# A change to a kernel

A Trainium2 kernel in raw Bass. Each change is traced through the code before it is run; then its result is given, and at the end why.

## The inputs

From the reference program:

~~~python
kernel_name = 'mk_adaln_ffn_d2_seqx_r4_24f8ba'
~~~

The reference program's inputs, by name, type and shape:

~~~text
x: float32 [64, 64, 1024]
itok_B_0_15: int32 [64]
itok_B_3_7: int32 [64]
L0_cond_weights: float32 [16, 64, 64]
L0_ffn_W_base: float32 [1024, 1024]
L0_ffn_b_base: float32 [1024]
L0_ffn_W_gate: float32 [8, 1024]
L0_ffn_A: float32 [8, 16, 1024]
L0_ffn_B: float32 [8, 1024, 16]
L1_cond_weight: float32 [8, 1024, 1024]
L1_ffn_A: float32 [8, 16, 1024]
L1_ffn_B: float32 [8, 1024, 16]
L1_ffn_Wr: float32 [8, 1024]
L1_ffn_br: float32 [8]
~~~

## The kernel

This version passes the check below. Parts that the changes do not touch are left out, as marked.

~~~python
from contextlib import ExitStack
import concourse.bass as bass
from concourse import mybir
F32 = mybir.dt.float32
F32R = mybir.dt.float32r
I32 = mybir.dt.int32
U32 = mybir.dt.uint32
ALU = mybir.AluOpType
ACT = mybir.ActivationFunctionType
AX = mybir.AxisListType
P = 128
SAMPLES = 64
CH = 64
D = 1024
KC = D // P
TOKENS = SAMPLES * CH
T = 512
ROUNDS = TOKENS // T
TILES = T // P
PER = T // CH
CONDS = 16
EXPERTS = 8
RANK = 16
HR = EXPERTS * RANK
HG = HR + EXPERTS
L1_SCALE = 16.0
UNITS = EXPERTS * KC
STAGE = KC
# ... lines 29 to 34 stand in the diff
            return ctx.enter_context(nc.sbuf_tensor(name, shape, dt))
        def ps(name):
            return ctx.enter_context(nc.psum_tensor(name, [P, T], F32))
        def sem(name):
            return ctx.enter_context(nc.semaphore(name))
        w_hi = sb("w_hi", [P, KC, D], F32R)
        with nc.sbuf_tensor("w_raw", [P, KC, D], F32) as w_raw:
            pass
        w_lo = sb("w_lo", [P, KC, D], F32R)
        with nc.sbuf_tensor("g_raw", [P, KC, 2, HG], F32) as g_raw:
            pass
        g_hl = sb("g_hl", [P, KC, 2, HG], F32R)
        b0_hi = sb("b0_hi", [P, D], F32R)
        with nc.sbuf_tensor("b0_raw", [P, D], F32) as b0_raw:
            pass
        b0_lo = sb("b0_lo", [P, D], F32R)
        b1_hi = sb("b1_hi", [P, D], F32R)
        with nc.sbuf_tensor("b1_raw", [P, D], F32) as b1_raw:
            pass
        b1_lo = sb("b1_lo", [P, D], F32R)
        yT = sb("yT", [P, 2, KC, T], F32R)
        x_rows = sb("x_rows", [P, TILES, D], F32)
        with nc.sbuf_tensor("stage", [P, STAGE, D], F32) as stage:
            pass
        xT = sb("xT", [P, 4, HALF, T], F32)
        with nc.sbuf_tensor("ag1_raw", [P, KC, HG], F32) as ag1_raw:
            pass
        x1T = sb("x1T", [P, 2, KC, 2, CH], F32R)
        adapter = sb("adapter", [P, SLOTS, KC, 2, HG], F32R)
        hwT = sb("hwT", [P, 2, T], F32R)
        lwT = sb("lwT", [P, 2, T], F32R)
        wc = sb("wc", [P, TILES, P], F32)
        identity = sb("identity", [P, P], F32)
        hg = sb("hg", [P, TILES, HG], F32)
        lg = sb("lg", [P, TILES, HG], F32)
        rows = sb("rows", [P, TILES, HR], F32)
        low_hi = sb("low_hi", [P, HG], F32)
        low_lo = sb("low_lo", [P, HG], F32)
        bias_cols = sb("bias_cols", [P, KC], F32)
        br_rows = sb("br_rows", [P, EXPERTS], F32)
# ... lines 75 to 83 left out
        top_d = sb("top_d", [P, TILES, 2], F32)
        top_exp = sb("top_exp", [P, TILES, 2], F32)
# ... lines 86 to 91 left out
        logits1 = sb("logits1", [P, TILES, EXPERTS], F32)
        max1 = sb("max1", [P, TILES], F32)
        below1 = sb("below1", [P, TILES, EXPERTS], F32)
        exp1 = sb("exp1", [P, TILES, EXPERTS], F32)
        sum1 = sb("sum1", [P, TILES], F32)
        inv1 = sb("inv1", [P, TILES], F32)
        inv16 = sb("inv16", [P, TILES], F32)
        score = sb("score", [P, TILES, EXPERTS], F32)
        scratch = x_rows[0:1, 0, :]
        EE = EXPERTS * EXPERTS
        asks = scratch[:, 0:EXPERTS * SAMPLES].rearrange("p (e s) -> p e s", e=EXPERTS)
        lower = scratch[:, 512:512 + EE].rearrange("p (e j) -> p e j", e=EXPERTS)
        pairs = scratch[:, 576:576 + EE].rearrange("p (j e) -> p j e", j=EXPERTS)
# ... lines 105 to 110 left out
        base_ps = [ps(f"base_ps{n}") for n in range(4)]
        mix_ps = [ps(f"mix_ps{n}") for n in range(2)]
        low_ps = ps("low_ps")
        out_ps = ps("out_ps")
        hg_banks = [mix_ps[0], mix_ps[1], low_ps, out_ps]
        low_banks = [low_ps, out_ps]
        ids_landed = sem("ids_landed")
        small_landed = sem("small_landed")
# ... lines 119 to 123 left out
        folded_stored = [sem(f"folded_stored{p}") for p in range(2)]
        plan_step = sem("plan_step")
        const_set = sem("const_set")
        expert_no_set = sem("expert_no_set")
# ... lines 128 to 133 stand in the diff
        wc_landed = sem("wc_landed")
        xT_landed = [sem(f"xT_landed{h}") for h in range(4)]
        stored = [sem(f"stored{h}") for h in range(4)]
        adapter_landed = [sem(f"adapter_landed{s}") for s in range(SLOTS)]
# ... lines 138 to 142 left out
        route_step = sem("route_step")
        top_exp_done = sem("top_exp_done")
        hwT_done = sem("hwT_done")
        hwT_hi_done = sem("hwT_hi_done")
        hwT_lo_done = sem("hwT_lo_done")
        main_done = sem("main_done")
        x1_done = sem("x1_done")
# ... lines 150 to 153 left out
        lg_done = sem("lg_done")
        score_step = sem("score_step")
        exp1_done = sem("exp1_done")
        lwT_done = sem("lwT_done")
        lwT_hi_done = sem("lwT_hi_done")
        lwT_lo_done = sem("lwT_lo_done")
        out_done = sem("out_done")
        final_done = sem("final_done")
# ... lines 162 to 169 stand in the diff
            return 2 * per * q + (per * r + n)
        def every_other(q, r, per):
            return per * q + (per * (r // 2) + per)
        def adapters_in_use(eng):
            eng.wait_ge(plan_step, PLAN_STEPS)
            return eng.value_load(plan[0:1, EXPERTS:EXPERTS + 1], min_val=2, max_val=EXPERTS)
        def adapter_at(eng, n):
            return eng.value_load(plan[0:1, bass.ds(n, 1)], min_val=0, max_val=EXPERTS - 1)
        def first_adapter(eng):
            eng.wait_ge(ids_landed, 16)
            return eng.value_load(ids[0:1, SAMPLES:SAMPLES + 1], min_val=0, max_val=EXPERTS - 1)
        def chunk(r, n):
            return xT[:, (2 * r + n // HALF) % 4, n % HALF, :]
# ... lines 183 to 186 left out
        def _(sp):
            def load_unit(e, c):
                sp.dma_start(stage[:, c, :], w1[bass.ds(KC * e + c, 1), :, :].rearrange("a p n -> (a p) n")
                             ).then_inc(unit_landed[c], 16)
            def load_x(q, r):
                for t in range(TILES):
                    sp.dma_start(x_rows[:, t, :], x[bass.ds(at(q, r, TILES, t), 1), :, :].rearrange("a p n -> (a p) n")
                                 ).then_inc(x_landed, 16)
            def load_wc(q, r):
                for i in range(PER):
                    no = sp.value_load(ids[0:1, bass.ds(at(q, r, PER, i), 1)], min_val=0, max_val=CONDS - 1)
                    half = slice((i % 2) * CH, (i % 2 + 1) * CH)
                    sp.dma_start(wc[half, i // 2, half], w_cond[bass.ds(no, 1), :, :].rearrange("a p n -> (a p) n")
                                 ).then_inc(wc_landed, 16)
            def load_w(k, half, many=1):
                cols = slice(half * T, (half + 1) * T)
                sp.dma_start(w_raw[:, k:k + many, cols], w0[:, k:k + many, cols]
                             ).then_inc(w_landed[k if half == 0 else KC + k // 2], 16)
            def load_xT(q, r, p):
                h = half_of(r, p)
# ... lines 207 to 218 stand in the diff
                    load_x(q, r + 1)
                    load_wc(q, r + 1)
                if l0:
                    load_xT(q, r, 0)
                    load_xT(q, r, 1)
                if l1:
                    for pair in range(4):
                        store_out(q, r - 1, pair)
            sp.dma_start(ids[:, SAMPLES:], adapter_ids).then_inc(ids_landed, 16)
            sp.dma_start(ag1_raw[:, :, :].rearrange("p k n -> p (k n)"), ag1).then_inc(ag1_landed, 16)
# ... lines 229 to 249 stand in the diff
            sp.dma_start(b1_raw[:, :], b1).then_inc(b_landed[1], 16)
            for p in range(2):
                sp.wait_ge(folded_stored[p], 16 * total)
            iteration(0, 0, l1=False)
            with sp.Fori(0, (ROUNDS - 2) // 2) as q:
# ... lines 255 to 263 stand in the diff
                pe.matmul(dst, st_hi, mv_lo, start=start, stop=False, skip_group_check=True)
                pe.matmul(dst, st_lo, mv_hi, start=False, stop=False, skip_group_check=True)
                return pe.matmul(dst, st_hi, mv_hi, start=False, stop=stop, skip_group_check=True)
            def fold(n):
                for c in range(KC):
                    pe.wait_ge(unit_landed[c], 16 * n + 16)
                    pe.wait_ge(unit_copied, KC * n + c + 1)
                    for oc in range(KC):
                        mm = pe.matmul(base_ps[c % BANKS][:, 0:HG], stage[:, c, oc * P:(oc + 1) * P],
                                       ag1_raw[:, oc, :], start=(oc == 0), stop=(oc == KC - 1))
                    mm.then_inc(unit_done, 1)
            def mix(q, r, k):
                if k == 0:
                    pe.wait_ge(x_landed, at(q, r, 16 * TILES, 16 * TILES))
                    pe.wait_ge(wc_landed, at(q, r, 16 * PER, 16 * PER))
                if k >= 2:
                    pe.wait_ge(yT_lo_done, at(q, r, KC, k - 1))
                for t in range(TILES):
                    mm = pe.matmul(mix_ps[k % 2][:, t * P:(t + 1) * P], x_rows[:, t, k * P:(k + 1) * P], wc[:, t, :],
                                   start=True, stop=True, skip_group_check=True)
                mm.then_inc(yT_done, 1)
            def gates(q, r):
                for t in range(TILES):
                    tile = slice(t * P, (t + 1) * P)
                    if t >= 2 and (r >= 1 or not isinstance(q, int)):
                        pe.wait_ge(final_done, at(q, r - 2, KC, 2 * KC - 1 + t - 2))
                    for k in range(KC):
                        if t == 0 and k in (0, KC - 1):
                            pe.wait_ge(yT_lo_done, at(q, r, KC, KC - 1 if k == 0 else KC))
                        pe.matmul(hg_banks[t][:, 0:2 * HG], yT[:, 0, k, tile], g_hl[:, k, :, :].rearrange("p h n -> p (h n)"),
                                  start=(k == 0), stop=False, skip_group_check=True)
# ... lines 295 to 321 stand in the diff
                                   start=(k == 0), stop=(k == KC - 1))
                mm.then_inc(low_done, 1)
            def turn_hw(q, r):
                pe.wait_ge(route_step, at(q, r, ROUTE_STEPS, ROUTE_STEPS))
# ... lines 326 to 353 stand in the diff
                        make_low(q, r - 1, k, low_banks)
                    if k == 5:
                        turn_hw(q, r)
# ... lines 357 to 385 stand in the diff
            pe.wait_ge(side_lo, SIDES)
# ... lines 387 to 401 stand in the diff
            act.dma_start(br_rows[:, :], br.partition_broadcast(P)).then_inc(small_landed, 16)
            act.dma_start(bias_cols[:, :], bias).then_inc(small_landed, 16)
            act.wait_ge(const_set, 5)
            act.activation(one_col[:, :], identity[:, 0:1], ACT.Exp)
            def take_unit(n, c, again):
                act.wait_ge(unit_done, KC * n + c + 1 + STAGE)
                if again:
                    act.wait_ge(folded_stored[c // HALF], 16 * n)
                if again or c >= 4:
                    act.wait_ge(folded_lo, KC * n + c - 3)
                act.copy(adapter[:, 0, c, 0, :], base_ps[c % BANKS][:, 0:HG])
                act.copy(hg[:, c % 4, :], base_ps[c % BANKS][:, 0:HG]).then_inc(unit_copied, 1)
            def take_adapter(n, e, again):
                for p in range(2):
                    half = slice(p * HALF, (p + 1) * HALF)
                    for c in range(p * HALF, (p + 1) * HALF):
                        take_unit(n, c, again)
                    act.wait_ge(folded_lo, KC * n + (p + 1) * HALF)
                    act.dma_start(folded[bass.ds(e, 1), :, half, :, :].rearrange("a p k h n -> (a p) k h n").bitcast(F32),
                                  adapter[:, 0, half, :, :].bitcast(F32)).then_inc(folded_stored[p], 16)
            def yT_high(q, r, k):
# ... lines 423 to 456 stand in the diff
            e = first_adapter(act)
            take_adapter(0, e, False)
            total = adapters_in_use(act)
            with act.Fori(1, total) as n:
                e = adapter_at(act, n)
                take_adapter(n, e, True)
            for k in range(KC):
                yT_high(0, 0, k)
            iteration(0, 0, l1=False)
            with act.Fori(0, (ROUNDS - 2) // 2) as q:
# ... lines 467 to 473 stand in the diff
                last = dve.memset(expert_no[:, e:e + 1], float(e))
            last.then_inc(expert_no_set, 1)
            dve.memset(max1[:, :], 0.0).then_inc(low_done, PER)
            dve.memset(inv16[:, :], 0.0).then_inc(final_done, KC)
            dve.memset(top_inv[:, :], 0.0).then_inc(unit_done, STAGE)
            dve.memset(inv1[:, :], 0.0).then_inc(unit_copied, BANKS)
            for h in range(4):
                dve.memset(sum1[:, h:h + 1], 0.0).then_inc(stored[h], 32)
# ... lines 482 to 484 left out
            over_e = [1, EXPERTS, EXPERTS]
            e_rows = expert_no[0:1, :].unsqueeze(2).to_broadcast(over_e)
            e_cols = expert_no[0:1, :].unsqueeze(1).to_broadcast(over_e)
# ... lines 488 to 490 left out
            plan_after(dve.tensor_tensor(asks[:, :, :], ids_f[:, :].unsqueeze(1).to_broadcast([1, EXPERTS, SAMPLES]),
                                         expert_no[0:1, :].unsqueeze(2).to_broadcast([1, EXPERTS, SAMPLES]),
                                         ALU.is_equal), 2)
            plan_after(dve.reduce_max(used[:, :], asks[:, :, :], AX.X), 3)
            plan_after(dve.tensor_scalar(not_first[:, :], expert_no[0:1, :], ids_f[:, 0:1], None,
                                         ALU.not_equal), 4)
            plan_after(dve.tensor_tensor(used[:, :], used[:, :], not_first[:, :], ALU.mult), 5)
            plan_after(dve.tensor_tensor(lower[:, :, :], e_cols, e_rows, ALU.is_le), 6)
            plan_after(dve.tensor_tensor(lower[:, :, :], lower[:, :, :],
                                         used[:, :].unsqueeze(1).to_broadcast(over_e), ALU.mult), 7)
            plan_after(dve.reduce_sum(used_before[:, :], lower[:, :, :], AX.X), 8)
            plan_after(dve.tensor_tensor(used_no[:, :], used[:, :], expert_no[0:1, :], ALU.mult), 9)
# ... lines 503 to 510 left out
            def split(hi, lo, raw, landed, n):
                dve.wait_ge(landed, 16)
                dve.tensor_copy(hi, raw).then_inc(side_hi, 1)
                dve.wait_ge(side_hi, n + 1)
                dve.tensor_tensor(lo, raw, hi, ALU.subtract).then_inc(side_lo, 1)
# ... lines 516 to 523 left out
            def x1T_low(q, r, i):
                for p in range(2):
                    dve.wait_ge(x1T_hi_done, at(q, r, 2 * PER, 2 * i + p + 1))
                    half = slice(p * HALF, (p + 1) * HALF)
                    dve.tensor_tensor(x1T[:, i % 2, half, 1, :], xT[:, half_of(r, p), :, i * CH:(i + 1) * CH],
                                      x1T[:, i % 2, half, 0, :], ALU.subtract).then_inc(x1T_lo_done, 1)
            def routing(q, r):
                def after(n):
                    dve.wait_ge(route_step, at(q, r, ROUTE_STEPS, n))
                def step(instruction):
                    instruction.then_inc(route_step, 1)
                over = [P, TILES, EXPERTS]
                dve.wait_ge(hg_copied, at(q, r, TILES, TILES))
                step(dve.reduce_max(max0[:, :], hg[:, :, HR:HG], AX.X))
                for t in range(TILES):
                    step(dve.max(top8[:, t, :], hg[:, t, HR:HG]))
                after(5)
                step(dve.tensor_tensor(top_d[:, :, :], top8[:, :, 0:2],
                                       max0[:, :].unsqueeze(2).to_broadcast([P, TILES, 2]), ALU.subtract))
                for t in range(TILES):
                    step(dve.max_index(top_at[:, t, :], top8[:, t, :], hg[:, t, HR:HG]))
# ... lines 545 to 547 left out
                step(dve.tensor_tensor(route_a[:, :, :], expert_no[:, :].unsqueeze(1).to_broadcast(over),
                                       top_no[:, :, 0:1].to_broadcast(over), ALU.is_equal))
                step(dve.tensor_tensor(route_b[:, :, :], expert_no[:, :].unsqueeze(1).to_broadcast(over),
                                       top_no[:, :, 1:2].to_broadcast(over), ALU.is_equal))
                dve.wait_ge(top_exp_done, at(q, r, 1, 1))
                step(dve.reduce_sum(top_sum[:, :], top_exp[:, :, :], AX.X))
                after(14)
                step(dve.reciprocal(top_inv[:, :], top_sum[:, :]))
                after(15)
                step(dve.tensor_tensor(top_w[:, :, :], top_exp[:, :, :],
                                       top_inv[:, :].unsqueeze(2).to_broadcast([P, TILES, 2]), ALU.mult))
                after(16)
                step(dve.tensor_tensor(route_a[:, :, :], route_a[:, :, :], top_w[:, :, 0:1].to_broadcast(over), ALU.mult))
                step(dve.tensor_tensor(route_b[:, :, :], route_b[:, :, :], top_w[:, :, 1:2].to_broadcast(over), ALU.mult))
                after(18)
                step(dve.tensor_tensor(route[:, :, :], route_a[:, :, :], route_b[:, :, :], ALU.add))
                after(19)
                step(dve.tensor_tensor(rows[:, :, :].rearrange("p t (e k) -> p t e k", k=RANK),
# ... lines 566 to 573 stand in the diff
                    half = slice(part * CH, (part + 1) * CH)
                    dve.reduce_sum(name[mine, :], bank[half, 0:2 * HG].rearrange("p (h n) -> p n h", h=2), AX.X
                                   ).then_inc(halves_summed, 1)
                dve.wait_ge(halves_summed, at(q, r, 2 * PER, 2 * i + 2))
# ... lines 578 to 625 stand in the diff
                copy_hg(q, r, 1)
                if l1:
                    x1T_low(q, r - 1, 1)
                copy_hg(q, r, 2)
                copy_hg(q, r, 3)
                routing(q, r)
                if l1:
                    for i in range(2, PER):
                        x1T_low(q, r - 1, i)
                        sum_low(q, r - 1, i - 2)
                hwT_low(q, r)
                if l1:
                    sum_low(q, r - 1, PER - 2)
# ... lines 639 to 645 stand in the diff
                    yT_low(q, r + 1, 0)
                    yT_low(q, r + 1, 1)
                if l1:
                    lwT_low(q, r - 1)
                for k in range(2, KC):
# ... lines 651 to 668 stand in the diff
                      HALF1 + k // 2)
            split(b1_hi[:, :], b1_lo[:, :], b1_raw[:, :], b_landed[1], SIDES - 1)
            dve.wait_ge(const_set, 5)
            dve.wait_ge(small_landed, 48)
            iteration(0, 0, l1=False)
# ... lines 674 to 692 stand in the diff
            pool.memset(wc[:, :, :], 0.0).then_inc(const_set, 2)
            pool.wait_ge(const_set, 3)
            pool.affine_select(out=identity[:, :], in_=identity[:, :], compare_op=ALU.not_equal, fill=1.0,
                               base=0, pattern=[[-1, P]], channel_multiplier=1).then_inc(const_set, 2)
            def low_of_adapter(n):
                for c in range(KC):
                    pool.wait_ge(unit_copied, KC * n + c + 1 + BANKS)
                    pool.tensor_tensor(adapter[:, 0, c, 1, :], hg[:, c % 4, :], adapter[:, 0, c, 0, :], ALU.subtract
# ... lines 701 to 705 left out
            def load_adapter(q, r, i):
                e = pool.value_load(ids[0:1, bass.ds(at(q, r, PER, SAMPLES + i), 1)], min_val=0, max_val=EXPERTS - 1)
                if i >= SLOTS:
                    pool.wait_ge(low_done, at(q, r, PER, PER + i - SLOTS + 1))
                elif r >= 1 or not isinstance(q, int):
                    pool.wait_ge(low_done, at(q, r - 1, PER, PER + (7, 8, 6)[i]))
                pool.dma_start(adapter[:, i % SLOTS, :, :, :], folded[bass.ds(e, 1), :, :, :, :].rearrange("a p k h n -> (a p) k h n")
                             ).then_inc(adapter_landed[i % SLOTS], 16)
            def iteration(q, r, l0=True, l1=True):
                if l1:
                    for i in range(SLOTS, PER):
                        load_adapter(q, r - 1, i)
# ... lines 718 to 723 stand in the diff
            iteration(0, 0, l1=False)
            with pool.Fori(0, (ROUNDS - 2) // 2) as q:
                for r in (1, 2):
                    iteration(q, r)
            iteration(0, ROUNDS - 1)
            iteration(0, ROUNDS, l0=False)
def unpack(got):
    got = got.reshape(ROUNDS, KC // 2, P, 2, T).transpose(0, 4, 1, 3, 2)
    return got.reshape(SAMPLES, CH, D)
def kernel(**inputs):
# ... lines 734 to 740 left out
    g0 = np.concatenate([get("L0_ffn_A").reshape(HR, D), get("L0_ffn_W_gate")], axis=0)
    ag1 = np.concatenate([get("L1_ffn_A").reshape(HR, D), get("L1_ffn_Wr")], axis=0)
    w1 = get("L1_cond_weight").reshape(EXPERTS, KC, P, KC, P).transpose(0, 3, 2, 1, 4).reshape(UNITS, P, D)
    x_turned = get("x").reshape(ROUNDS, T, 2, HALF, P).transpose(0, 2, 4, 3, 1).reshape(2 * ROUNDS, P, HALF, T)
    arrays = {
# ... lines 746 to 750 left out
        "w0": chunked(get("L0_ffn_W_base").T, D).reshape(P, KC, D),
# ... lines 752 to 771 left out
~~~

## The check

Each version is built for the chip and then run in the instruction-level simulator with its race detector on. The run must end, and the outputs must be finite and agree with the reference within bounds. A version can fail by a data race, a semaphore race, a deadlock, NaN or inf, wrong values, a read of memory that it has not written, or a refusal by the build. The simulator fills memory that was never written with NaN and refuses most reads of bytes that still belong to an earlier tile.

## Change 1, to the kernel above

~~~diff
--- before.py
+++ after.py
@@ -29,6 +29,9 @@
 BANKS = 4
 SLOTS = 3
 HALF = KC // 2
+WARM = 24
+A, B = slice(0, T // 2), slice(T // 2, T)
+ALL = slice(0, T)
 def build(nc, x, x_turned, cond_ids, adapter_ids, w_cond, w0, g0, bias, b0, w1, ag1, b1, br, folded, out):
     with ExitStack() as ctx:
         def sb(name, shape, dt):
@@ -128,6 +131,8 @@
         g_landed = sem("g_landed")
         w_landed = [sem(f"w_landed{n}") for n in range(KC + 4)]
         b_landed = [sem(f"b_landed{n}") for n in range(2)]
+        g_split_hi = sem("g_split_hi")
+        g_split = sem("g_split")
         side_hi = sem("side_hi")
         side_lo = sem("side_lo")
         x_landed = sem("x_landed")
@@ -162,8 +167,8 @@
         PLAN_STEPS = 14
         ROUTE_STEPS = 20
         SCORE_STEPS = 8
-        SIDES = 1 + KC + 1 + 4 + 1
-        HALF0 = 1 + KC
+        SIDES = KC + 1 + 4 + 1
+        HALF0 = KC
         B0_SPLIT = HALF0 + 1
         HALF1 = B0_SPLIT
         def at(q, r, per, n=0):
@@ -207,12 +212,12 @@
                 sp.wait_ge(stored[h], every_other(q, r, 32))
                 sp.dma_start(xT[:, h, :, :], x_turned[bass.ds(at(q, r, 2, p), 1), :, :, :].rearrange("a p k n -> (a p) k n")
                              ).then_inc(xT_landed[h], 16)
-            def store_out(q, r, pair):
+            def store_out(q, r, pair, toks=ALL):
                 h = half_of(r, pair // 2)
-                sp.wait_ge(final_done, at(q, r, KC, KC + 2 * pair + 2))
+                sp.wait_ge(final_done, at(q, r + (toks == B), KC, KC + 2 * pair + 2))
                 two = slice(2 * (pair % 2), 2 * (pair % 2) + 2)
-                sp.dma_start(out[bass.ds(at(q, r, 4, pair), 1), :, :, :].rearrange("a p k n -> (a p) k n"), xT[:, h, two, :]
-                             ).then_inc(stored[h], 16)
+                sp.dma_start(out[bass.ds(at(q, r, 4, pair), 1), :, :, toks].rearrange("a p k n -> (a p) k n"),
+                             xT[:, h, two, toks]).then_inc(stored[h], 16)
             def iteration(q, r, l0=True, l1=True, ahead=True):
                 if ahead:
                     sp.wait_ge(yT_done, at(q, r + 1, KC))
@@ -229,21 +234,19 @@
             e = first_adapter(sp)
             for c in range(KC):
                 load_unit(e, c)
+            sp.wait_ge(const_set, 5)
+            sp.wait_ge(small_landed, 48)
+            load_wc(0, 0)
             total = adapters_in_use(sp)
-            load_x(0, 0)
-            sp.dma_start(g_raw[:, :, 1, :], g0).then_inc(g_landed, 16)
-            for k in range(HALF):
-                load_w(k, 0)
             with sp.Fori(1, total) as n:
                 e = adapter_at(sp, n)
                 for c in range(KC):
                     sp.wait_ge(unit_done, KC * n + c + 1)
                     load_unit(e, c)
-            for k in range(HALF, KC):
+            load_x(0, 0)
+            sp.dma_start(g_raw[:, :, 1, :], g0).then_inc(g_landed, 16)
+            for k in range(KC):
                 load_w(k, 0)
-            sp.wait_ge(const_set, 5)
-            sp.wait_ge(small_landed, 48)
-            load_wc(0, 0)
             sp.dma_start(b0_raw[:, :], b0).then_inc(b_landed[0], 16)
             for k in range(0, KC, 2):
                 load_w(k, 1, 2)
@@ -255,9 +258,11 @@
                 for r in (1, 2):
                     iteration(q, r)
             iteration(0, ROUNDS - 1, ahead=False)
-            iteration(0, ROUNDS, l0=False, ahead=False)
+            for toks in (A, B):
+                for pair in range(4):
+                    store_out(0, ROUNDS - 1, pair, toks)
             for h in range(4):
-                sp.wait_ge(stored[h], 32 * ROUNDS // 2 + 32)
+                sp.wait_ge(stored[h], 32 * ROUNDS // 2 + 32 + (32 if h >= 2 else 0))
         @block.tensor
         def _(pe):
             def product(dst, st_hi, st_lo, mv_hi, mv_lo, start, stop):
@@ -295,27 +300,31 @@
                         mm = pe.matmul(hg_banks[t][:, 0:HG], yT[:, 1, k, tile], g_hl[:, k, 0, :],
                                        start=False, stop=(k == KC - 1), skip_group_check=True)
                     mm.then_inc(hg_done, 1)
-            def base(q, r, half, k):
+            def base(q, r, half, k, toks=ALL):
+                bank = ALL if toks == ALL else A
                 for n in range(4):
                     if k == 0:
                         if half == 1:
-                            pe.wait_ge(x1_done, at(q, r, KC, n + 1))
-                        elif r >= 1 or not isinstance(q, int):
+                            pe.wait_ge(x1_done, at(q, r + (toks == B), KC, n + 1))
+                        elif toks == B:
+                            pe.wait_ge(x1_done, at(q, r, KC, HALF + n + 1))
+                        elif half == 0 and (r >= 1 or not isinstance(q, int)):
                             pe.wait_ge(x1_done, at(q, r - 1, KC, HALF + n + 1))
                     cols = slice((HALF * half + n) * P, (HALF * half + n + 1) * P)
-                    product(base_ps[n][:, :], w_hi[:, k, cols], w_lo[:, k, cols], yT[:, 0, k, :], yT[:, 1, k, :],
-                            k == 0, False)
-            def delta(half):
+                    product(base_ps[n][:, bank], w_hi[:, k, cols], w_lo[:, k, cols], yT[:, 0, k, toks],
+                            yT[:, 1, k, toks], k == 0, False)
+            def delta(half, toks=ALL):
+                bank = ALL if toks == ALL else A
                 for n in range(4):
                     cols = slice((HALF * half + n) * P, (HALF * half + n + 1) * P)
-                    product(base_ps[n][:, :], b0_hi[:, cols], b0_lo[:, cols], hwT[:, 0, :], hwT[:, 1, :], False, True
-                            ).then_inc(main_done, 1)
+                    product(base_ps[n][:, bank], b0_hi[:, cols], b0_lo[:, cols], hwT[:, 0, toks], hwT[:, 1, toks],
+                            False, True).then_inc(main_done, 1)
             def make_low(q, r, i, banks):
                 pe.wait_ge(adapter_landed[i % SLOTS], 16 * at(q, r, (3, 3, 2)[i % SLOTS], i // SLOTS + 1))
                 pe.wait_ge(x1T_lo_done, at(q, r, 2 * PER, 2 * i + 2))
-                if i >= len(banks):
-                    pe.wait_ge(lg_done, at(q, r, PER, i - len(banks) + 1))
-                bank = banks[i % len(banks)]
+                if i >= 2:
+                    pe.wait_ge(lg_done, at(q, r, PER, i - 1))
+                bank = banks[i % 2]
                 for k in range(KC):
                     mm = pe.matmul(bank[:, 0:2 * HG], x1T[:, i % 2, k, :, :].rearrange("p h n -> p (h n)"),
                                    adapter[:, i % SLOTS, k, :, :].rearrange("p h n -> p (h n)"),
@@ -326,28 +335,28 @@
                 for t in range(TILES):
                     mm = pe.transpose(mix_ps[0][:, t * P:(t + 1) * P], rows[:, t, :], identity[:, :])
                 mm.then_inc(hwT_done, 1)
-            def turn_lw(q, r):
+            def turn_lw(q, r, tiles=range(TILES)):
                 pe.wait_ge(score_step, at(q, r, SCORE_STEPS, SCORE_STEPS))
-                for t in range(TILES):
+                for t in tiles:
                     mm = pe.transpose(low_ps[:, t * P:(t + 1) * P], rows[:, t, :], identity[:, :])
                 mm.then_inc(lwT_done, 1)
-            def make_out(q, r, n, bank, free):
+            def make_out(q, r, n, bank, free, toks=ALL):
                 if n == 0:
                     pe.wait_ge(lwT_lo_done, at(q, r, 1, 1))
                 if free:
                     pe.wait_ge(final_done, at(q, r, KC, KC + free))
                 cols = slice(n * P, (n + 1) * P)
-                product(bank[:, :], b1_hi[:, cols], b1_lo[:, cols], lwT[:, 0, :], lwT[:, 1, :], True, True
+                product(bank, b1_hi[:, cols], b1_lo[:, cols], lwT[:, 0, toks], lwT[:, 1, toks], True, True
                         ).then_inc(out_done, 1)
-            def iteration(q, r, l1=True, ahead=True):
+            def iteration(q, r, l1=True, ahead=True, toks=ALL):
                 first = isinstance(q, int) and r == 0
                 if first:
-                    pe.wait_ge(side_lo, 1)
+                    pe.wait_ge(g_split, 1)
                 gates(q, r)
                 for k in range(KC):
                     if first:
-                        pe.wait_ge(side_lo, 2 + k)
-                    base(q, r, 0, k)
+                        pe.wait_ge(side_lo, 1 + k)
+                    base(q, r, 0, k, toks)
                     if l1:
                         if k < 2:
                             pe.wait_ge(hg_copied, at(q, r, TILES, TILES))
@@ -357,29 +366,31 @@
                 pe.wait_ge(hwT_lo_done, at(q, r, 1, 1))
                 if first:
                     pe.wait_ge(side_lo, B0_SPLIT)
-                delta(0)
+                delta(0, toks)
                 for k in range(KC):
                     if first:
                         pe.wait_ge(side_lo, HALF1 + k // 2 + 1)
-                    base(q, r, 1, k)
+                    base(q, r, 1, k, toks)
                     if ahead:
                         mix(q, r + 1, k)
                     if l1 and k == 1:
                         turn_lw(q, r - 1)
                     if l1 and k >= 2:
-                        make_out(q, r - 1, k - 2, out_ps, k - 2)
-                if l1:
-                    make_out(q, r - 1, KC - 2, low_ps, 0)
-                delta(1)
-                if l1:
-                    make_out(q, r - 1, KC - 1, out_ps, KC - 2)
+                        make_out(q, r - 1, k - 2, out_ps[:, :], k - 2)
+                if l1:
+                    make_out(q, r - 1, KC - 2, low_ps[:, :], 0)
+                delta(1, toks)
+                if l1:
+                    make_out(q, r - 1, KC - 1, out_ps[:, :], KC - 2)
+            pe.wait_ge(const_set, 5)
+            for _ in range(WARM):
+                pe.transpose(mix_ps[0][:, 0:P], identity[:, :], identity[:, :])
             pe.wait_ge(ag1_landed, 16)
             fold(0)
             total = adapters_in_use(pe)
             with pe.Fori(1, total) as n:
                 fold(n)
             pe.wait_ge(unit_copied, KC * total + BANKS)
-            pe.wait_ge(const_set, 5)
             for k in range(KC):
                 mix(0, 0, k)
             iteration(0, 0, l1=False)
@@ -387,15 +398,27 @@
             with pe.Fori(0, (ROUNDS - 2) // 2) as q:
                 for r in (1, 2):
                     iteration(q, r)
-            iteration(0, ROUNDS - 1, ahead=False)
-            for i in range(PER):
-                if i == 0:
-                    pe.wait_ge(final_done, KC * ROUNDS)
-                make_low(0, ROUNDS - 1, i, low_banks)
-            turn_lw(0, ROUNDS - 1)
-            pe.wait_ge(x1_done, KC * ROUNDS)
+            last = ROUNDS - 1
+            iteration(0, last, ahead=False, toks=A)
+            for k in range(KC):
+                base(0, last, 0, k, B)
+                if 2 <= k < 2 + HALF:
+                    if k < 4:
+                        pe.wait_ge(final_done, KC * ROUNDS - 1 + k - 2)
+                    make_low(0, last, k - 2, low_banks)
+            delta(0, B)
+            for k in range(KC):
+                base(0, last, 1, k, B)
+                if k == 1:
+                    turn_lw(0, last, range(TILES // 2))
+                for n in ((), (), (0,), (1, 2), (3, 4), (5, 6), (7,), ())[k]:
+                    make_out(0, last, n, (out_ps, low_ps)[n % 2][:, A], max(n - 1, 0), A)
+            delta(1, B)
+            for i in range(HALF, PER):
+                make_low(0, last, i, mix_ps)
+            turn_lw(0, ROUNDS, range(TILES // 2, TILES))
             for n in range(KC):
-                make_out(0, ROUNDS - 1, n, base_ps[n % 4], max(n - 3, 0))
+                make_out(0, ROUNDS, n, base_ps[n % 4][:, A], max(n - 3, 0), B)
         @block.scalar
         def _(act):
             act.dma_start(ids[:, 0:SAMPLES], cond_ids).then_inc(small_landed, 16)
@@ -423,34 +446,37 @@
                 act.wait_ge(yT_done, at(q, r, KC, k + 1))
                 act.copy(yT[:, 0, k, :], mix_ps[k % 2][:, :]).then_inc(yT_hi_done, 1)
             def x1T_high(q, r, i):
-                if i == 0:
-                    act.wait_ge(x1_done, at(q, r, KC, KC))
+                last = isinstance(q, int) and r == ROUNDS - 1
+                if i == 0 or i == HALF and last:
+                    act.wait_ge(x1_done, at(q, r + (i == HALF), KC, KC))
                 act.wait_ge(low_done, at(q, r, PER, PER + i - 1))
                 for p in range(2):
                     act.copy(x1T[:, i % 2, p * HALF:(p + 1) * HALF, 0, :], xT[:, half_of(r, p), :, i * CH:(i + 1) * CH]
                              ).then_inc(x1T_hi_done, 1)
-            def iteration(q, r, l0=True, l1=True, ahead=True):
+            def score_exp(q, r, tiles=slice(0, TILES)):
+                act.wait_ge(score_step, at(q, r, SCORE_STEPS, 3))
+                act.activation(exp1[:, tiles, :], below1[:, tiles, :], ACT.Exp).then_inc(exp1_done, 1)
+            def lwT_high(q, r, toks=ALL):
+                act.wait_ge(lwT_done, at(q, r, 1, 1))
+                act.copy(lwT[:, 0, toks], low_ps[:, toks]).then_inc(lwT_hi_done, 1)
+            def iteration(q, r, l1=True, ahead=True):
                 if l1:
                     x1T_high(q, r - 1, 0)
                     x1T_high(q, r - 1, 1)
-                if l0:
-                    act.wait_ge(route_step, at(q, r, ROUTE_STEPS, 6))
-                    act.activation(top_exp[:, :, :], top_d[:, :, :], ACT.Exp).then_inc(top_exp_done, 1)
+                act.wait_ge(route_step, at(q, r, ROUTE_STEPS, 6))
+                act.activation(top_exp[:, :, :], top_d[:, :, :], ACT.Exp).then_inc(top_exp_done, 1)
                 if l1:
                     for i in range(2, PER):
                         x1T_high(q, r - 1, i)
-                if l0:
-                    act.wait_ge(hwT_done, at(q, r, 1, 1))
-                    act.copy(hwT[:, 0, :], mix_ps[0][:, :]).then_inc(hwT_hi_done, 1)
-                if l1:
-                    act.wait_ge(score_step, at(q, r - 1, SCORE_STEPS, 3))
-                    act.activation(exp1[:, :, :], below1[:, :, :], ACT.Exp).then_inc(exp1_done, 1)
+                act.wait_ge(hwT_done, at(q, r, 1, 1))
+                act.copy(hwT[:, 0, :], mix_ps[0][:, :]).then_inc(hwT_hi_done, 1)
+                if l1:
+                    score_exp(q, r - 1)
                 if ahead:
                     yT_high(q, r + 1, 0)
                     yT_high(q, r + 1, 1)
                 if l1:
-                    act.wait_ge(lwT_done, at(q, r - 1, 1, 1))
-                    act.copy(lwT[:, 0, :], low_ps[:, :]).then_inc(lwT_hi_done, 1)
+                    lwT_high(q, r - 1)
                 if ahead:
                     for k in range(2, KC):
                         yT_high(q, r + 1, k)
@@ -467,7 +493,11 @@
                 for r in (1, 2):
                     iteration(q, r)
             iteration(0, ROUNDS - 1, ahead=False)
-            iteration(0, ROUNDS, l0=False, ahead=False)
+            for p in range(2):
+                for i in range(p * HALF, (p + 1) * HALF):
+                    x1T_high(0, ROUNDS - 1, i)
+                score_exp(0, ROUNDS - 1 + p, slice(2 * p, 2 * p + 2))
+                lwT_high(0, ROUNDS - 1 + p, (A, B)[p])
         @block.vector
         def _(dve):
             for e in range(EXPERTS):
@@ -566,8 +596,8 @@
                                        hg[:, :, 0:HR].rearrange("p t (e k) -> p t e k", k=RANK),
                                        route[:, :, :].unsqueeze(3).to_broadcast([P, TILES, EXPERTS, RANK]),
                                        ALU.mult))
-            def sum_low(q, r, i):
-                bank = low_banks[i % 2]
+            def sum_low(q, r, i, banks=low_banks):
+                bank = banks[i % 2]
                 mine = slice((i % 2) * CH, (i % 2 + 1) * CH)
                 dve.wait_ge(low_done, at(q, r, PER, PER + i + 1))
                 for part, name in enumerate((low_hi, low_lo)):
@@ -578,48 +608,54 @@
                 dve.tensor_tensor(lg[mine, i // 2, :], low_hi[mine, :], low_lo[mine, :], ALU.add).then_inc(lg_done, 1)
             def score_after(q, r, n):
                 dve.wait_ge(score_step, at(q, r, SCORE_STEPS, n))
-            def score_logits(q, r):
-                over = [P, TILES, EXPERTS]
-                dve.wait_ge(lg_done, at(q, r, PER, PER))
-                dve.tensor_tensor(logits1[:, :, :], lg[:, :, HR:HG], br_rows[:, :].unsqueeze(1).to_broadcast(over), ALU.add
-                                  ).then_inc(score_step, 1)
+            def score_logits(q, r, t0=0, t1=TILES):
+                tiles = slice(t0, t1)
+                over = [P, t1 - t0, EXPERTS]
+                dve.wait_ge(lg_done, at(q, r - (t0 > 0), PER, t1 * PER // TILES))
+                dve.tensor_tensor(logits1[:, tiles, :], lg[:, tiles, HR:HG],
+                                  br_rows[:, :].unsqueeze(1).to_broadcast(over), ALU.add).then_inc(score_step, 1)
                 score_after(q, r, 1)
-                dve.reduce_max(max1[:, :], logits1[:, :, :], AX.X).then_inc(score_step, 1)
+                dve.reduce_max(max1[:, tiles], logits1[:, tiles, :], AX.X).then_inc(score_step, 1)
                 score_after(q, r, 2)
-                dve.tensor_tensor(below1[:, :, :], logits1[:, :, :], max1[:, :].unsqueeze(2).to_broadcast(over),
-                                  ALU.subtract).then_inc(score_step, 1)
-            def scoring(q, r):
-                over = [P, TILES, EXPERTS]
+                dve.tensor_tensor(below1[:, tiles, :], logits1[:, tiles, :],
+                                  max1[:, tiles].unsqueeze(2).to_broadcast(over), ALU.subtract).then_inc(score_step, 1)
+            def scoring(q, r, t0=0, t1=TILES):
+                tiles = slice(t0, t1)
+                over = [P, t1 - t0, EXPERTS]
                 dve.wait_ge(exp1_done, at(q, r, 1, 1))
-                dve.reduce_sum(sum1[:, :], exp1[:, :, :], AX.X).then_inc(score_step, 1)
+                dve.reduce_sum(sum1[:, tiles], exp1[:, tiles, :], AX.X).then_inc(score_step, 1)
                 score_after(q, r, 4)
-                dve.reciprocal(inv1[:, :], sum1[:, :]).then_inc(score_step, 1)
+                dve.reciprocal(inv1[:, tiles], sum1[:, tiles]).then_inc(score_step, 1)
                 score_after(q, r, 5)
-                dve.tensor_scalar(inv16[:, :], inv1[:, :], L1_SCALE, None, ALU.mult).then_inc(score_step, 1)
+                dve.tensor_scalar(inv16[:, tiles], inv1[:, tiles], L1_SCALE, None, ALU.mult).then_inc(score_step, 1)
                 score_after(q, r, 6)
-                dve.tensor_tensor(score[:, :, :], exp1[:, :, :], inv16[:, :].unsqueeze(2).to_broadcast(over), ALU.mult
-                                  ).then_inc(score_step, 1)
+                dve.tensor_tensor(score[:, tiles, :], exp1[:, tiles, :], inv16[:, tiles].unsqueeze(2).to_broadcast(over),
+                                  ALU.mult).then_inc(score_step, 1)
                 score_after(q, r, 7)
-                dve.tensor_tensor(rows[:, :, :].rearrange("p t (e k) -> p t e k", k=RANK),
-                                  lg[:, :, 0:HR].rearrange("p t (e k) -> p t e k", k=RANK),
-                                  score[:, :, :].unsqueeze(3).to_broadcast([P, TILES, EXPERTS, RANK]),
+                dve.tensor_tensor(rows[:, tiles, :].rearrange("p t (e k) -> p t e k", k=RANK),
+                                  lg[:, tiles, 0:HR].rearrange("p t (e k) -> p t e k", k=RANK),
+                                  score[:, tiles, :].unsqueeze(3).to_broadcast([P, t1 - t0, EXPERTS, RANK]),
                                   ALU.mult).then_inc(score_step, 1)
             def hwT_low(q, r):
                 dve.wait_ge(hwT_hi_done, at(q, r, 1, 1))
                 dve.tensor_tensor(hwT[:, 1, :], mix_ps[0][:, :], hwT[:, 0, :], ALU.subtract).then_inc(hwT_lo_done, 1)
-            def lwT_low(q, r):
+            def lwT_low(q, r, toks=ALL):
                 dve.wait_ge(lwT_hi_done, at(q, r, 1, 1))
-                dve.tensor_tensor(lwT[:, 1, :], low_ps[:, :], lwT[:, 0, :], ALU.subtract).then_inc(lwT_lo_done, 1)
-            def add_base(q, r, n):
+                dve.tensor_tensor(lwT[:, 1, toks], low_ps[:, toks], lwT[:, 0, toks], ALU.subtract
+                                  ).then_inc(lwT_lo_done, 1)
+            def add_base(q, r, n, toks=ALL):
+                bank = ALL if toks == ALL else A
+                row = chunk(r, n)[:, toks]
                 if n % HALF == 0:
                     dve.wait_ge(xT_landed[half_of(r, n // HALF)], every_other(q, r, 16))
-                dve.wait_ge(main_done, at(q, r, KC, n + 1))
-                dve.scalar_tensor_tensor(chunk(r, n), base_ps[n % HALF][:, :], bias_cols[:, n:n + 1], chunk(r, n),
+                dve.wait_ge(main_done, at(q, r + (toks == B), KC, n + 1))
+                dve.scalar_tensor_tensor(row, base_ps[n % HALF][:, bank], bias_cols[:, n:n + 1], row,
                                          ALU.add, ALU.add).then_inc(x1_done, 1)
-            def final(q, r, n, bank):
-                dve.wait_ge(out_done, at(q, r, KC, n + 1))
-                dve.tensor_tensor(chunk(r, n), chunk(r, n), bank[:, :], ALU.add).then_inc(final_done, 1)
-            def iteration(q, r, l1=True, ahead=True):
+            def final(q, r, n, bank, toks=ALL):
+                row = chunk(r, n)[:, toks]
+                dve.wait_ge(out_done, at(q, r + (toks == B), KC, n + 1))
+                dve.tensor_tensor(row, row, bank, ALU.add).then_inc(final_done, 1)
+            def iteration(q, r, l1=True, ahead=True, toks=ALL):
                 copy_hg(q, r, 0)
                 if l1:
                     x1T_low(q, r - 1, 0)
@@ -639,7 +675,7 @@
                     sum_low(q, r - 1, PER - 1)
                     score_logits(q, r - 1)
                 for n in range(HALF):
-                    add_base(q, r, n)
+                    add_base(q, r, n, toks)
                 if l1:
                     scoring(q, r - 1)
                 if ahead:
@@ -651,18 +687,17 @@
                     if ahead:
                         yT_low(q, r + 1, k)
                     if l1:
-                        final(q, r - 1, k - 2, out_ps)
-                if l1:
-                    final(q, r - 1, KC - 2, low_ps)
+                        final(q, r - 1, k - 2, out_ps[:, :])
+                if l1:
+                    final(q, r - 1, KC - 2, low_ps[:, :])
                 for n in range(HALF, KC):
-                    add_base(q, r, n)
-                if l1:
-                    final(q, r - 1, KC - 1, out_ps)
-            split(g_hl[:, :, 0, :], g_hl[:, :, 1, :], g_raw[:, :, 1, :], g_landed, 0)
-            for k in range(KC):
-                split(w_hi[:, k, 0:T], w_lo[:, k, 0:T], w_raw[:, k, 0:T], w_landed[k], 1 + k)
+                    add_base(q, r, n, toks)
+                if l1:
+                    final(q, r - 1, KC - 1, out_ps[:, :])
             for k in range(KC):
                 yT_low(0, 0, k)
+            for k in range(KC):
+                split(w_hi[:, k, 0:T], w_lo[:, k, 0:T], w_raw[:, k, 0:T], w_landed[k], k)
             split(b0_hi[:, :], b0_lo[:, :], b0_raw[:, :], b_landed[0], HALF0)
             for k in range(0, KC, 2):
                 split(w_hi[:, k:k + 2, T:D], w_lo[:, k:k + 2, T:D], w_raw[:, k:k + 2, T:D], w_landed[KC + k // 2],
@@ -674,19 +709,35 @@
             with dve.Fori(0, (ROUNDS - 2) // 2) as q:
                 for r in (1, 2):
                     iteration(q, r)
-            iteration(0, ROUNDS - 1, ahead=False)
-            x1T_low(0, ROUNDS - 1, 0)
-            x1T_low(0, ROUNDS - 1, 1)
-            for i in range(2, PER):
-                x1T_low(0, ROUNDS - 1, i)
-                sum_low(0, ROUNDS - 1, i - 2)
-            sum_low(0, ROUNDS - 1, PER - 2)
-            sum_low(0, ROUNDS - 1, PER - 1)
-            score_logits(0, ROUNDS - 1)
-            scoring(0, ROUNDS - 1)
-            lwT_low(0, ROUNDS - 1)
+            last = ROUNDS - 1
+            iteration(0, last, ahead=False, toks=A)
+            x1T_low(0, last, 0)
+            x1T_low(0, last, 1)
+            x1T_low(0, last, 2)
+            sum_low(0, last, 0)
+            x1T_low(0, last, 3)
+            for i in range(1, HALF):
+                sum_low(0, last, i)
+            score_logits(0, last, 0, TILES // 2)
+            for n in range(HALF):
+                add_base(0, last, n, B)
+            scoring(0, last, 0, TILES // 2)
+            lwT_low(0, last, A)
             for n in range(KC):
-                final(0, ROUNDS - 1, n, base_ps[n % 4])
+                final(0, last, n, (out_ps, low_ps)[n % 2][:, A], A)
+            for n in range(HALF, KC):
+                add_base(0, last, n, B)
+            for i in range(HALF, PER):
+                x1T_low(0, last, i)
+                if i >= HALF + 2:
+                    sum_low(0, last, i - 2, mix_ps)
+            sum_low(0, last, PER - 2, mix_ps)
+            sum_low(0, last, PER - 1, mix_ps)
+            score_logits(0, ROUNDS, TILES // 2, TILES)
+            scoring(0, ROUNDS, TILES // 2, TILES)
+            lwT_low(0, ROUNDS, B)
+            for n in range(KC):
+                final(0, last, n, base_ps[n % 4][:, A], B)
         @block.gpsimd
         def _(pool):
             pool.memset(identity[:, :], 0.0).then_inc(const_set, 1)
@@ -718,6 +769,10 @@
                 if l0:
                     for i in range(SLOTS):
                         load_adapter(q, r, i)
+            pool.wait_ge(g_landed, 16)
+            pool.tensor_copy(g_hl[:, :, 0, :], g_raw[:, :, 1, :]).then_inc(g_split_hi, 1)
+            pool.wait_ge(g_split_hi, 1)
+            pool.tensor_tensor(g_hl[:, :, 1, :], g_raw[:, :, 1, :], g_hl[:, :, 0, :], ALU.subtract).then_inc(g_split, 1)
             for p in range(2):
                 pool.wait_ge(folded_stored[p], 16 * total)
             pool.tensor_tensor(wait_col[:, :], identity[:, 0:1], identity[:, 0:1], ALU.add)
~~~

### Trace

1. Hunks in order.
- Constants `WARM = 24`, `A = 0:256`, `B = 256:512`, `ALL`.
- New semaphores `g_split_hi`, `g_split`; `SIDES` 14, `HALF0` 8.
- `store_out` takes `toks`; its `final_done` wait shifts one round for B.
- SP prologue: `load_wc(0,0)` moves before the fold loop; `load_x`, the `g_raw` DMA and `load_w(0..7, 0)` move after it.
- SP tail: eight half stores; `stored[2]`, `stored[3]` waits grow by 32.
- PE `base`, `delta`, `turn_lw`, `make_out` take token halves; 24 warm transposes into `mix_ps[0]`; new A/B tail using `low_banks`, `mix_ps`, `base_ps`.
- ACT: helpers `score_exp`, `lwT_high`; two-half tail.
- DVE: tile and token ranges; the g split is removed; `yT_low(0,0,k)` precedes the w splits; new tail.
- Pool: the g split into `g_hl`.

2. Side counts. DVE splits are now w k=0..7 (n=k), b0 (n=8), four second halves (`HALF1 + k // 2` = 9..12), b1 (n=13). The total of 14 equals `SIDES`. PE waits `side_lo` ≥ 1+k, 9, 10..13, 14, each matching its split.

3. Prologue cycle? `load_wc` needs `const_set` 5 and `small_landed` 48, raised early by Pool and ACT. It writes `wc` after the memset, which `const_set` covers. `yT_low(0,0,k)` depends on `mix(0,0,k)`, which needs `x_landed` and `wc_landed`, and neither needs a split. `g_landed` is raised after SP's fold loop, which waits `unit_done` from PE folds. Those need `unit_copied`, then `folded_lo` from `low_of_adapter`. The Pool g split sits just above the `folded_stored` wait on `total`; the loop calling `low_of_adapter` is in lines 701 to 705, left out, printed above that point. On the printed order no cycle forms.

4. Does `load_x(0,0)` collide with `scratch = x_rows[0:1, 0, :]`? It still follows `adapters_in_use(sp)`, whose `plan_step` ≥ 14 wait closes the plan's use.

5. Aliases. `w_raw` is freed and `w_lo` takes its bytes; likewise `g_raw` and `g_hl`, `stage` and `xT`, `ag1_raw` and `x1T`. `g_raw[:, :, 1, :]` is the low slot of `g_hl`. Pool copies to slot 0, waits `g_split_hi`, then subtracts in place, and PE waits `g_split` ≥ 1 before `gates`. Ordering holds.

6. Is the Pool operand legal? It is SBUF only, F32 in and F32R out. The printed `pool.tensor_tensor(adapter[:, 0, c, 1, :], hg[...], adapter[:, 0, c, 0, :], ...)` already writes and reads F32R on Pool. For `tensor_copy` into F32R on GpSimd the Trainium skill does not say; this stays open.

7. Warm transposes. They read `identity` after `pe.wait_ge(const_set, 5)` and write `mix_ps[0][:, 0:128]`, fp32, which nobody reads. The next access is `mix(0,0,0)` with `start=True`, also on PE. The Trainium skill, "PSUM — Partial Sum Buffer", states that matmuls start and complete in program order. The `const_set` wait moved earlier and still precedes `mix`.

8. Round 7, A. `base` writes `base_ps[n][:, A]`. `main_done` reaches 64, and `add_base` A raises `x1_done` from 57 to 64. `base` B half 0 waits `at(0,7,8,5+n)` = 61..64, the A reads of the same banks. `delta(0,B)` gives `main_done` 65..68, and `add_base` B waits 65+n. Half 1 waits `x1_done` 65..68, then `main_done` reaches 69..72 and `x1_done` 72.

9. Tail `make_low` i=0..3 at k=2..5. `final_done` starts at 8, and round r, chunk n gives 8+8r+n+1. Round 6 chunk 6 (in `low_ps`) is 63 and chunk 7 (in `out_ps`) is 64. The waits are `64 - 1 + 0` = 63 and 64, exact. Samples 0..3 are columns 0:256 of `xT`, done at `x1_done` 64, which ACT awaits at i=0. `lg_done` waits 57 and 58 free the banks for i=2 and 3. ACT i=2 waits `low_done` 56+8+1 = 65, make_low 0. DVE order: `x1T_low` 2 needs make_low 0, `x1T_low` 3 needs make_low 1, and make_low 2 needs `sum_low` 0, issued before `x1T_low` 3. The chain resolves.

10. A scoring. `score_logits` waits `lg_done` 56+4 = 60. `score_step` runs 57..64 with `exp1_done` 8. `turn_lw` waits 64, which is after `lg_done` 60, so `low_ps` has been read. It writes `low_ps[:, 0:256]`; `lwT_done`, `lwT_hi_done` and `lwT_lo_done` reach 8. `rows` tiles 0 and 1 were last read by the `turn_lw` of round 6, and DVE waited on that through `lwT_low`.

11. `make_out` A alternates `out_ps`, `low_ps`. n=0 waits `lwT_lo_done` 8, which also frees `low_ps` for n=1. For n≥2, `free` = n−1 waits `final_done` 64+n−1, the final of n−2 in the same bank. `out_done` goes 57..64 and `final` A waits 57+n. On DVE the finals come after `add_base` B 0..3, which PE needs at k=0, so there is no cycle. `final_done` reaches 72.

12. B low path. ACT i=4 waits `x1_done` `at(0,8,8,8)`; read as 8·8+8 = 72, as in step 8, and `low_done` 67. `make_low` 4 and 5 write `mix_ps`, last read by `copy_hg` and `hwT_low` long before on DVE. They wait `lg_done` 59 and 60; i=6 and 7 wait 61 and 62, the `sum_low` 4 and 5. `low_hi` and `low_lo` rewrites follow the earlier `lg` adds, known through the `lg_done` 60 wait for i=4 and 5, and through make_low's 61 and 62 for i=6 and 7. Pool `load_adapter` waits on `low_done` in unchanged order.

13. B scoring. `lg_done` `at(0,7,8,8)` = 64; steps run 65..72; `score_exp` waits 67 and `exp1_done` reaches 9. `turn_lw(0,8)` waits 72 and writes `low_ps[:, 256:512]`. The last DVE read of that bank is final A n=7 (72). PE passed `x1T_lo_done` waits on DVE instructions issued after it, and `score_step` 72, from instructions later still. The direct link is DVE queue order plus many intervening waits. `lwT` B counts are 9.

14. `make_out(0,8,n)` into `base_ps[n%4][:, A]`. The `add_base` reads end at `x1_done` 72, carried through ACT's wait to `x1T_hi_done`, DVE and PE. The old explicit `x1_done` wait is removed, but this chain replaces it. n≥4 waits 72+n−3, final B of n−4. `final` B waits `out_done` 65+n.

15. Stores. A waits `final_done` 66, 68, 70, 72; B waits 74..80. Round 7 uses h = 14%4 = 2 and 3. Each h gets preset 32 plus four rounds of 32, making 160; h=2 and 3 get two extra stores, making 192, which matches. A stores read columns 0:256 while DVE writes 256:512, so the bytes are disjoint, and the DRAM slices are disjoint too. No `load_xT` follows them.

16. Weighing. Every count traced agrees, and no cycle or uncovered read was followed to a failure. The riskiest new access is `turn_lw(0, ROUNDS, ...)` writing `low_ps` after final A n=7, closed by `pe.wait_ge(score_step, ...)` at 72. Next come the `base_ps` reuse closed through `x1_done` 72 and the Pool copy into F32R. The forecast is a pass, with a race report or a build refusal as residual risks.

Verdict before the run: it passes the check (chance of passing: 72 in 100).

### Result

The version passed the check. It also gave the right result on a Trainium2 chip.

## Why change 1 passed

A near version failed with a data race:

~~~text
PsumBankConflict: PSUM bank conflict (core 0): DVE READ(base_ps0) and the earlier PE WRITE(base_ps0) both use PSUM bank 0, partitions 0-31, and nothing orders them: the earlier instruction is PE instruction #3395 and engine DVE is only synchronized with PE instructions through #3371.
Prior Instruction I-3033 :  PE Matmult out=[dt.float32@base_ps0_set+256:[[512, 128], [1, 256]]] in=[dt.float32r@yT_set+512:[[8192, 128], [1, 256]], dt.float32r@w_hi_set+1536:[[8192, 128], [1, 128]]] start_tensor_calc=False stop_tensor_calc=False tile_size=(128, 128) tile_position=(0, 0) 
[cut]
~~~

From that version to this one:

~~~diff
--- before.py
+++ after.py
@@ -302,11 +302,11 @@
                     mm.then_inc(hg_done, 1)
             def base(q, r, half, k, toks=ALL):
-                bank = ALL if toks == ALL else (A, B)[half]
+                bank = ALL if toks == ALL else A
                 for n in range(4):
                     if k == 0:
-                        if toks == B:
-                            pe.wait_ge(x1_done, at(q, r, KC, HALF * half + n + 1))
-                        elif half == 1 and toks == ALL:
-                            pe.wait_ge(x1_done, at(q, r, KC, n + 1))
+                        if half == 1:
+                            pe.wait_ge(x1_done, at(q, r + (toks == B), KC, n + 1))
+                        elif toks == B:
+                            pe.wait_ge(x1_done, at(q, r, KC, HALF + n + 1))
                         elif half == 0 and (r >= 1 or not isinstance(q, int)):
                             pe.wait_ge(x1_done, at(q, r - 1, KC, HALF + n + 1))
@@ -315,5 +315,5 @@
                             yT[:, 1, k, toks], k == 0, False)
             def delta(half, toks=ALL):
-                bank = ALL if toks == ALL else (A, B)[half]
+                bank = ALL if toks == ALL else A
                 for n in range(4):
                     cols = slice((HALF * half + n) * P, (HALF * half + n + 1) * P)
@@ -645,5 +645,5 @@
                                   ).then_inc(lwT_lo_done, 1)
             def add_base(q, r, n, toks=ALL):
-                bank = ALL if toks == ALL else (A, B)[n // HALF]
+                bank = ALL if toks == ALL else A
                 row = chunk(r, n)[:, toks]
                 if n % HALF == 0:
~~~

The tightest place is the reuse of the four `base_ps` banks in the split last round. Each is `[P, T]` fp32, one whole 2 KiB bank. The Trainium skill, "PSUM — Partial Sum Buffer", states that two engines on one bank and quadrant collide even at disjoint columns, so the guard must go by bank, not by address.

The near version put half 0 in columns `A` and half 1 in columns `B` through `(A, B)[half]`. With `toks == A` and `half == 1` none of its branches fired, so PE started half 1 with no `x1_done` wait. The message shows a PE write at `base_ps0_set+256`, 256 columns wide, unordered against a DVE read of `base_ps0`. That read is likely `add_base` of chunk 0 in round 7. Message and skill page agree.

The passing version keeps every pass in `A` and makes the first matmul of each pass wait for the previous read of that bank. `if half == 1: pe.wait_ge(x1_done, at(q, r + (toks == B), KC, n + 1))` gives 57..60 for A and 65..68 for B. `elif toks == B` gives 61..64. `add_base` in turn waits `main_done` 57..72. The unchanged kernel had the half 1 wait without condition.

The trace in hindsight. The forecast was right. Step 8 decided it: its counts for B (61..64, 65..68, 72) are correct. It did not state the half 1 wait for A, `x1_done` 57..60, which is the wait the near version lacked. Step 1 misstates one move: only `load_w(0..3, 0)` moved after the fold loop, since `load_w(4..7, 0)` already stood there; Step 3 rested on the left-out loop around `low_of_adapter`, steps 3 and 12 also on the left-out `yT_low` and `copy_hg`, and step 15 on the left-out `half_of`. The build and the chip run settle step 6's doubt about the Pool `tensor_copy` into F32R. The race detector raised nothing on the `low_ps` reuse in step 13 or the removed `x1_done` wait in step 14.

To carry over. When a change splits a PSUM tile into column halves, check that every PE pass into it still waits for the last DVE or ACT read of the whole bank, since disjoint columns of one bank and quadrant do not separate two engines. Evaluate each branch of the rewritten wait for every combination of half and token range.
